# A change to a kernel

A Trainium2 kernel in raw Bass. Each change is traced through the code before it is run; then its result is given, and at the end why.

## The inputs

The reference program's inputs, by name, type and shape:

~~~text
L0_attn_x: float32 [2, 512, 256]
L0_attn_Wq: float32 [256, 256]
L0_attn_bq: float32 [256]
L0_attn_Wk: float32 [256, 256]
L0_attn_bk: float32 [256]
L0_attn_Wv: float32 [256, 256]
L0_attn_bv: float32 [256]
L0_ffn_gate_w: float32 [64, 256]
L0_ffn_w_gate_up: float32 [64, 352, 256]
L0_ffn_w_down: float32 [64, 256, 176]
L0_ffn_ws_gate_up: float32 [704, 256]
L0_ffn_ws_down: float32 [256, 352]
~~~

## The kernel

This version passes the check below. Parts that the changes do not touch are left out, as marked.

~~~python
from contextlib import ExitStack
import concourse.bass as bass
from concourse import mybir
P = 128
T, H = 1024, 256
NC = T // P
E, TOPK, F = 64, 6, 176
FS = 352
FSP = 118
HEADS, D = 8, 32
HG = P // D
NG = H // P
SEQ_CHUNKS = 4
ROW = H + 2 * E
EXTRA = 1
TILES = E + EXTRA
RING = 12
FIRST_LOADS = 6
TILE_BITS = 7
F1 = 96
F2 = F - F1
W1C = 4 * F
W2C = 2 * H
AHEAD = 8
Y_BUFS = 8
PARTS = 5
BIG = 3.0e38
UNCHOSEN = 4096.0
SKIP = 4096
WARM_UP = 14
PACE = 3
LOOP_PACE = 2
LO_POOL = 3
LISTED_AT = 9
POOL_SUMS = (2, 4)
# ... lines 36 to 48 left out
PLAN = {}
# ... lines 50 to 53 left out
def states_before(c):
    return sum(1 for n in range(c) if n % SEQ_CHUNKS < SEQ_CHUNKS - 1)
def fw_of(f):
    return min(FSP, FS - f * FSP)
def build(nc, x, wq, wkv, bq, bkv, gate, sgu, sdn, w1, w2, c32, c16, out):
    f32, f16, i32 = mybir.dt.float32, mybir.dt.float16, mybir.dt.int32
    ALU = mybir.AluOpType
    ACT = mybir.ActivationFunctionType
    AX = mybir.AxisListType.X
    table = nc.dram_tensor("table", [T, ROW], f32, kind="Internal").ap()
    parts = nc.dram_tensor("parts", [T * TOPK, H], f32, kind="Internal").ap()
    with ExitStack() as ctx:
        def sb(name, shape, dt=f32):
            return ctx.enter_context(nc.sbuf_tensor(name, shape, dt))
        def sem(name):
            return ctx.enter_context(nc.semaphore(name))
        k32 = sb("k32", [P, C32W])
        k16 = sb("k16", [P, C16W], f16)
        def c_32(n):
            return k32[:, C32[n][0]:C32[n][1]]
        def c_16(n):
            return k16[:, C16[n][0]:C16[n][1]]
        ident = c_32("ident")
        def slab(name, words):
            return sb(name, [P, words])
        def view(s, at, *dims, dt=f32):
            n = 1
            for d in dims:
                n *= d
            v = s[:, at:at + n * mybir.dt.size(dt) // 4]
            if dt != f32:
                v = v.bitcast(dt)
            names = "abcd"[:len(dims)]
            return v.rearrange(f"p ({' '.join(names)}) -> p {' '.join(names)}", **dict(zip(names, dims)))
        tab_slab = slab("tab_slab", NC * ROW)
        tab = view(tab_slab, 0, NC, ROW)
        y = view(tab_slab, 0, Y_BUFS, H)
        x_sb = sb("x_sb", [P, NC, H])
        qT = sb("qT", [P, NG, T])
        xnT = sb("xnT", [P, NG, T])
        stats = sb("stats", [P, NC, 6])
        mv = sb("mv", [P, NC, 2])
        rs = sb("rs", [P, 4, NC])
        gate_sb = sb("gate_sb", [P, NG, E])
        with nc.sbuf_tensor("early_w", [P, 3 * NG * H], f32) as early_w:
            wq_sb = view(early_w, 0, NG, H)
            wkv_sb = view(early_w, NG * H, NG, 2 * H)
        xT_both = sb("xT_both", [P, 4, H])
        xT, xT_lo = xT_both[:, 0:2, :], xT_both[:, 2:4, :]
        aT = sb("aT", [P, 2, 2 * P])
        bq_sb = sb("bq_sb", [P, NG])
        bkv_sb = sb("bkv_sb", [P, 2 * H])
        sdn_sb = sb("sdn_sb", [P, 3, H])
        sgu_sb = sb("sgu_sb", [P, NG, 2 * FS])
        LG = NC * (E + 2)
        NE = NC * E
        route = slab("route", 2 * LG + 2 * NE)
        lg = view(route, 0, NC, E + 2)
        lgm = view(route, LG, NC, E + 2)
        ex = view(route, 2 * LG, NC, E)
        exm = view(route, 2 * LG + NE, NC, E)
        ov_sel = view(route, NE, NC, E)
        ov_hot = view(route, 2 * NE, NC, P, dt=f16)
        rank_i = sb("rank_i", [P, NE], i32)
        rank_f = sb("rank_f", [P, NE])
        digits = slab("digits", AHEAD * ROW)
        lo_i = view(digits, 0, NE, dt=i32)
        hi_i = view(digits, NE, NE, dt=i32)
        lo_h = view(digits, 2 * NE, NE, dt=f16)
        hi_h = view(digits, 2 * NE + NE // 2, NE, dt=f16)
        rows = view(digits, 0, AHEAD, ROW)
        top8 = sb("top8", [P, NC, 8])
        neg_max = sb("neg_max", [P, NC])
# ... lines 127 to 149 left out
        with nc.sbuf_tensor("first_slots", [P, FIRST_LOADS * W1C], f32), \
                nc.sbuf_tensor("xn_hi", [P, NG, T], f32) as xn_hi, nc.sbuf_tensor("xn_lo", [P, NG, T], f32) as xn_lo:
            pass
        w1_slab = slab("w1_ring", RING * W1C)
        w1_sb = view(w1_slab, 0, RING, W1C)
        part_sb = view(w1_slab, 0, PARTS, TOPK * H)
        with nc.sbuf_tensor("first_w2_slots", [P, FIRST_LOADS * W2C], f32), \
                nc.sbuf_tensor("wkv_hi", [P, NG, 2 * H], f32) as wkv_hi, \
                nc.sbuf_tensor("wkv_lo", [P, NG, 2 * H], f32) as wkv_lo:
            pass
        w2_sb = sb("w2_ring", [P, RING, W2C])[0:F1]
        sg = sb("sg", [P, 2, F])
        act = sb("act", [P, 2, 2 * F1])
        w_split = slab("w_split", 6 * 4 * F)
        w_hi = view(w_split, 0, 4, 4 * F)
        w_lo = view(w_split, 4 * 4 * F, 2, 4 * F)
        kv = sb("kv", [P, NC, 2 * H])
        late = slab("late", 12 * NE)
        lo_hot = view(late, 0, NC * 8, 16, 8, dt=f16)
        hi_hot = view(late, 16 * NE // 2, 8, NC, E, dt=f16)
        sact = view(late, 0, 3, T)
        stmp = view(late, 3 * T, 2, 512)
        pT = view(late, 3 * T + 1024, 2, 512)
        kT = view(late, 3 * T + 2048, 2, NG * P)
        state = view(late, 3 * T + 2048 + 512, 2, H)
        ps = [ctx.enter_context(nc.psum_tensor(f"ps{b}", [P, 512], f32)) for b in range(8)]
        XT, AT, Y = ps[0], ps[1], ps[4]
        S0, S1, KO = ps[5], ps[6], ps[7]
        def gu_bank(t):
            return ps[2 + t % 2]
        def shared_bank(m, o):
            return ps[2 + o] if m % 2 == 0 else ps[5 + o]
        def shared_out(c):
            return (ps[7], ps[0], ps[1])[c % 3]
        x_in = [sem(f"x_in{n}") for n in range(4)]
        ident_in, c16_in, c32_in, gate_in = sem("ident_in"), sem("c16_in"), sem("c32_in"), sem("gate_in")
        wq_in, wkv_in, bias_in, shared_in = sem("wq_in"), sem("wkv_in"), sem("bias_in"), sem("shared_in")
        w_in = [sem(f"w_in{s}") for s in range(RING)]
        dve_step = sem("dve_step")
        var_ready, std_ready = sem("var_ready"), sem("std_ready")
# ... lines 190 to 197 left out
        digits_ready, counts_read, places_ready = sem("digits_ready"), sem("counts_read"), sem("places_ready")
        ov_ready = sem("ov_ready")
        zero_ready, rows_zero, silu_zero, act_zero = sem("zero_ready"), sem("rows_zero"), sem("silu_zero"), sem("act_zero")
        xhi_ready, wkv_hi_ready, xlo_ready, wkv_lo_ready = (
            sem("xhi_ready"), sem("wkv_hi_ready"), sem("xlo_ready"), sem("wkv_lo_ready"))
        q_ps, q_sb, q_scaled = sem("q_ps"), sem("q_sb"), sem("q_scaled")
        kv_ps, kv_sb, kvb_ready, keys_ready = sem("kv_ps"), sem("kv_sb"), sem("kvb_ready"), sem("keys_ready")
        rows_in = [sem(f"rows_in{r}") for r in range(AHEAD)]
        gidx_ready, sidx_ready, extra_ready = sem("gidx_ready"), sem("sidx_ready"), sem("extra_ready")
        xT_ps, xT_sb, xlo_sb = sem("xT_ps"), sem("xT_sb"), sem("xlo_sb")
        whi_sb, wlo_sb = sem("whi_sb"), sem("wlo_sb")
        gu_ps, sg_sb, act_sb = sem("gu_ps"), sem("sg_sb"), sem("act_sb")
        aT_ps, aT_sb = sem("aT_ps"), sem("aT_sb")
        y_ps, y_sb = sem("y_ps"), sem("y_sb")
        y_out = [sem(f"y_out{b}") for b in range(Y_BUFS)]
        ov_hot_ready, ov_list_ps, ov_idx_ready, ov_expert_ready = (
            sem("ov_hot_ready"), sem("ov_list_ps"), sem("ov_idx_ready"), sem("ov_expert_ready"))
        ov_rows_in, ov_w_in, sw_out, ov_steps = sem("ov_rows_in"), sem("ov_w_in"), sem("sw_out"), sem("ov_steps")
        shg_ps, shu_ps, stmp_sb, sact_sb = sem("shg_ps"), sem("shu_ps"), sem("stmp_sb"), sem("sact_sb")
        kT_ps, kT_sb, s_ps, p_sb = sem("kT_ps"), sem("kT_sb"), sem("s_ps"), sem("p_sb")
# ... lines 218 to 227 left out
        parts_v = parts.rearrange("(c p k) h -> p c (k h)", p=P, k=TOPK)
        def rr(ap):
            return ap.bitcast(mybir.dt.float32r)
        def bc(ap, shape):
            return ap.unsqueeze(2).to_broadcast(shape)
        def w_loaded(t):
            return 32 * (t // RING + 1)
        def y_stored(b):
            return 16 * len(range(b, TILES, Y_BUFS))
        block = ctx.enter_context(nc.Block())
        @block.sync
        def _(sp):
# ... lines 240 to 249 left out
            def load_expert(t):
                s = t % RING
                sp.dma_start(w1_sb[:, s, :], w1[t, :, :]).then_inc(w_in[s], 16)
                sp.dma_start(w2_sb[:, s, :], w2[t, :, :]).then_inc(w_in[s], 16)
            for t in range(RING):
                if t == FIRST_LOADS:
                    sp.dma_start(sdn_sb[0:FSP, :, :], sdn.rearrange("(f p) h -> p f h", p=FSP)).then_inc(shared_in, 16)
                    sp.dma_start(sgu_sb[:], sgu).then_inc(shared_in, 16)
                    sp.wait_ge(rows_in[1], 16)
                    sp.wait_ge(kv_ps, NC)
                if t >= PACE:
                    sp.wait_ge(w_in[t - PACE], 32)
                load_expert(t)
            for t in range(RING, TILES):
                sp.wait_ge(y_ps, t - RING + 1)
                sp.wait_ge(w_in[(t - LOOP_PACE) % RING], w_loaded(t - LOOP_PACE))
                if t < E:
                    load_expert(t)
                else:
# ... lines 269 to 271 left out
                    sp.dma_start(w1_sb[:, s, :], w1[bass.ds(e, 1), :, :].rearrange("a p c -> p (a c)"))\
                        .then_inc(w_in[s], 16)
                    sp.dma_start(w2_sb[:, s, :], w2[bass.ds(e, 1), :, :].rearrange("a p c -> p (a c)"))\
                        .then_inc(w_in[s], 16)
            sp.wait_ge(ov_ready, 1)
            n_ov = sp.value_load(ov_n[0:1, 0:1], min_val=0, max_val=E - 1)
            with sp.If(n_ov > 0):
                with sp.Fori(0, n_ov) as j:
# ... lines 280 to 284 left out
                    sp.dma_start(w1_sb[:, 0, :], w1[bass.ds(e, 1), :, :].rearrange("a p c -> p (a c)"))\
                        .then_inc(ov_w_in, 16)
                    sp.dma_start(w2_sb[:, 0, :], w2[bass.ds(e, 1), :, :].rearrange("a p c -> p (a c)"))\
                        .then_inc(ov_w_in, 16)
            sp.wait_ge(sw_out, n_ov * 16 + 16)
            for b in range(Y_BUFS):
                sp.wait_ge(y_out[b], y_stored(b))
            dve_sums = [c for c in range(NC) if c not in POOL_SUMS]
            def wait_summed(c):
                if c in POOL_SUMS:
                    sp.wait_ge(res_pool, POOL_SUMS.index(c) + 1)
                else:
                    sp.wait_ge(res_sb, dve_sums.index(c) + 1)
# ... lines 298 to 306 left out
        def _(pool):
            G = nc.gpsimd
# ... lines 309 to 313 left out
            for k in range(NG):
                pool.wait_ge(xhi_ready, k + 1)
                G.tensor_tensor(rr(xn_lo[:, k, :]), xnT[:, k, :], xn_hi[:, k, :], ALU.subtract).then_inc(xlo_ready, 1)
            pool.wait_ge(wkv_hi_ready, 1)
            G.tensor_tensor(rr(wkv_lo[:]), wkv_sb[:], wkv_hi[:], ALU.subtract).then_inc(wkv_lo_ready, 1)
            pool.wait_ge(chosen_ready, 1)
            pool.wait_ge(ex_ready, NC)
# ... lines 321 to 337 left out
            def gather(t):
                r = t % AHEAD
                pool.indirect_dma_start(
                    out=rows[:, r, :], out_offset=None, in_=table,
                    in_offset=bass.IndirectOffsetOnAxis(ap=gidx[:, t:t + 1], axis=0),
                    bounds_check=T - 1, oob_is_err=False).then_inc(rows_in[r], 16)
            def scatter(t):
                b = t % Y_BUFS
                pool.wait_ge(y_sb, t + 1)
                pool.wait_ge(sidx_ready, t + 1)
                pool.indirect_dma_start(
                    out=parts, out_offset=bass.IndirectOffsetOnAxis(ap=sidx[:, t:t + 1], axis=0),
                    in_=y[:, b, :], in_offset=None,
                    bounds_check=T * TOPK - 1, oob_is_err=False).then_inc(y_out[b], 16)
            def scale_q(n, g):
                pool.wait_ge(q_sb, 2 * g + n + 1)
                part = qT[:, g, n * 512:(n + 1) * 512].rearrange("p (c i) -> p c i", i=P)
                G.tensor_tensor(part, part, c_32("qscale")[:, g * P:(g + 1) * P].unsqueeze(1).to_broadcast([P, 4, P]),
                                ALU.mult).then_inc(q_scaled, 1)
            def add_bias(c):
                pool.wait_ge(kv_sb, c + 1)
                G.tensor_tensor(kv[:, c, :], kv[:, c, :], bkv_sb[:], ALU.add).then_inc(kvb_ready, 1)
            def scale_keys(c):
                pool.wait_ge(kvb_ready, c + 1)
                G.tensor_tensor(kv[:, c, 0:H], kv[:, c, 0:H], c_32("kscale"), ALU.mult).then_inc(keys_ready, 1)
# ... lines 363 to 367 left out
            for t in range(TILES):
                if t + AHEAD < TILES:
                    pool.wait_ge(sidx_ready, t + 1)
                    if t + AHEAD >= E:
                        pool.wait_ge(extra_ready, t + AHEAD - E + 1)
                    gather(t + AHEAD)
                if t >= 2:
# ... lines 375 to 387 left out
            with pool.If(n_ov > 0):
                with pool.Fori(0, n_ov) as j:
# ... lines 390 to 398 left out
                    pool.indirect_dma_start(
                        out=parts, out_offset=bass.IndirectOffsetOnAxis(ap=ov_idx[:, 1:2], axis=0),
                        in_=y[:, 0, :], in_offset=None,
                        bounds_check=T * TOPK - 1, oob_is_err=False).then_inc(sw_out, 16)
            for n, c in enumerate(POOL_SUMS):
                part = part_sb[:, c % PARTS, :]
                pool.wait_ge(parts_in[c % PARTS], 16)
# ... lines 406 to 415 left out
        def _(act_e):
            act_e.wait_ge(var_ready, 1)
            nc.scalar.activation(rs[:, 1, :], rs[:, 0, :], ACT.Sqrt).then_inc(std_ready, 1)
            for n in range(2):
                act_e.wait_ge(xnT_ps, n + 1)
                nc.scalar.copy(xnT[:, 0, n * 512:(n + 1) * 512], ps[n][:]).then_inc(xnT_a, 1)
            for k, ready in enumerate((xnT_a, xnT_v)):
                act_e.wait_ge(ready, 2)
                nc.scalar.copy(rr(xn_hi[:, k, :]), xnT[:, k, :]).then_inc(xhi_ready, 1)
            act_e.wait_ge(wkv_in, 16)
            nc.scalar.copy(rr(wkv_hi[:]), wkv_sb[:]).then_inc(wkv_hi_ready, 1)
            act_e.wait_ge(shifted_ready, 1)
            for c in range(NC):
# ... lines 429 to 433 left out
                    act_e.wait_ge(exm_ready, 1)
                    for c in range(NC):
                        nc.scalar.activation(lgm[:, c, 0:E], exm[:, c, :], ACT.Identity,
                                             accum_out=sm[:, 1, c:c + 1]).then_inc(sums_ready, 1)
                act_e.wait_ge(q_ps, n + 1)
                nc.scalar.activation(qT[:, n // 2, (n % 2) * 512:(n % 2 + 1) * 512], ps[n % 2][:], ACT.Identity,
                                     bias=bq_sb[:, n // 2:n // 2 + 1]).then_inc(q_sb, 1)
            act_e.wait_ge(silu_zero, 1)
            nc.scalar.activation(silu_try[:], silu_try[:], ACT.Silu)
            def split_w(t):
                act_e.wait_ge(w_in[t % RING], w_loaded(t))
                if t >= 4:
                    act_e.wait_ge(gu_ps, t - 3)
                nc.scalar.copy(rr(w_hi[:, t % 4, :]), w1_sb[:, t % RING, :]).then_inc(whi_sb, 1)
            def evac_xT(t):
                act_e.wait_ge(xT_ps, t + 1)
                if t >= 2:
                    act_e.wait_ge(gu_ps, t - 1)
                nc.scalar.copy(rr(xT[:, t % 2, :]), XT[:, 0:H]).then_inc(xT_sb, 1)
            def silu(t):
                act_e.wait_ge(gu_ps, t + 1)
                if t >= 2:
                    act_e.wait_ge(act_sb, t - 1)
                nc.scalar.activation(sg[:, t % 2, :], gu_bank(t)[:, 0:F], ACT.Silu).then_inc(sg_sb, 1)
            def evac_aT(t):
                act_e.wait_ge(aT_ps, t + 1)
                if t >= 2:
                    act_e.wait_ge(y_ps, t - 1)
                nc.scalar.copy(aT[0:F1, t % 2, :], AT[0:F1, 0:2 * P]).then_inc(aT_sb, 1)
            def evac_y(t):
                act_e.wait_ge(y_ps, t + 1)
                if t >= Y_BUFS:
                    act_e.wait_ge(y_out[t % Y_BUFS], 16 * (t // Y_BUFS))
                nc.scalar.copy(y[:, t % Y_BUFS, :], Y[:, 0:H]).then_inc(y_sb, 1)
            def shared_silu(m):
                w = fw_of(m % 3)
                act_e.wait_ge(shg_ps, m + 1)
                if m >= 2:
                    act_e.wait_ge(sact_sb, m - 1)
                nc.scalar.activation(stmp[0:w, m % 2, :], shared_bank(m, 0)[0:w, :], ACT.Silu).then_inc(stmp_sb, 1)
            def evac_keys(c):
                act_e.wait_ge(kT_ps, c + 1)
                if c >= 2:
                    act_e.wait_ge(s_ps, c - 1)
                nc.scalar.copy(kT[:, c % 2, :], KO[:, 0:H]).then_inc(kT_sb, 1)
            for c in range(NC):
                act_e.wait_ge(kv_ps, c + 1)
                nc.scalar.copy(kv[:, c, :], ps[c % 4][:]).then_inc(kv_sb, 1)
                if c >= NC - 3 and c < NC - 1:
                    split_w(c - (NC - 3))
            evac_xT(0)
            split_w(2)
            silu(0)
            evac_xT(1)
            for t in range(TILES):
                if t + 3 < TILES:
                    split_w(t + 3)
                piece, c = PLAN.get(t - 1, (None, 0))
                if piece == "keys":
                    evac_keys(c)
                if t + 1 < TILES:
                    silu(t + 1)
                if t + 2 < TILES:
                    evac_xT(t + 2)
                if t >= 1:
                    evac_y(t - 1)
                evac_aT(t)
            evac_y(TILES - 1)
            act_e.wait_ge(ov_ready, 1)
            n_ov = act_e.value_load(ov_n[0:1, 0:1], min_val=0, max_val=E - 1)
            with act_e.If(n_ov > 0):
                with act_e.Fori(0, n_ov) as j:
                    act_e.wait_ge(ov_w_in, j * 32 + 32)
                    nc.scalar.copy(rr(w_hi[:, 0, :]), w1_sb[:, 0, :]).then_inc(whi_sb, 1)
                    act_e.wait_ge(xT_ps, j + (TILES + 1))
                    nc.scalar.copy(rr(xT[:, 0, :]), XT[:, 0:H]).then_inc(xT_sb, 1)
                    act_e.wait_ge(gu_ps, j + (TILES + 1))
                    nc.scalar.activation(sg[:, 0, :], gu_bank(0)[:, 0:F], ACT.Silu).then_inc(sg_sb, 1)
                    act_e.wait_ge(aT_ps, j + (TILES + 1))
                    nc.scalar.copy(aT[0:F1, 0, :], AT[0:F1, 0:2 * P]).then_inc(aT_sb, 1)
                    act_e.wait_ge(y_ps, j + (TILES + 1))
                    act_e.wait_ge(y_out[0], y_stored(0))
                    act_e.wait_ge(sw_out, j * 16 + 16)
                    nc.scalar.copy(y[:, 0, :], Y[:, 0:H]).then_inc(y_sb, 1)
            for m in range(6):
                shared_silu(m)
        @block.vector
        def _(dve):
            step = [0]
            def link(ins):
                step[0] += 1
                ins.then_inc(dve_step, 1)
                dve.wait_ge(dve_step, step[0])
            V = nc.vector
# ... lines 528 to 541 left out
            for c in range(NC):
                V.tensor_scalar(tab[:, c, 0:H], x_sb[:, c, :], mv[:, c, 0:1], rs[:, 2, c:c + 1],
                                ALU.subtract, ALU.mult).then_inc(xn_ready, 1)
            V.memset(lg[:, :, E:E + 2], BIG)
            V.memset(ov_ones[:], 1.0)
# ... lines 547 to 589 left out
            V.tensor_tensor(tab[:, :, H + E:ROW], rank_f[:].rearrange("p (c e) -> p c e", e=E),
                            bc(c_32("ones_before"), [P, NC, E]), ALU.subtract).then_inc(places_ready, 1)
            dve.wait_ge(diag_ps, 1)
            V.tensor_tensor(diag[:].rearrange("p g b e -> p (g b) e"), ps[7][:].rearrange("p (gb e) -> p gb e", e=8),
                            c_32("mask8").unsqueeze(1).to_broadcast([P, 64, 8]), ALU.mult).then_inc(diag_ready, 1)
            dve.wait_ge(slot_ps, 1)
            def indices(lst, tmp, g_out):
                link(V.tensor_scalar(tmp, lst, 0.0, float(SKIP + 1), ALU.is_equal, ALU.mult))
                return V.scalar_tensor_tensor(g_out, lst, -1.0, tmp, ALU.add, ALU.add)
            indices(ps[4][:, 0:E], slot_t[:], gidx[:, 0:E]).then_inc(gidx_ready, 1)
            dve.wait_ge(places_ready, 1)
            link(V.tensor_copy(rank_f[:], rank_i[:]))
            dve.wait_ge(rank_ps, 2)
            link(V.tensor_scalar(ov_i[:], ps[6][:, 0:E], -1.0, 0.0, ALU.add, ALU.max))
            link(V.tensor_scalar(ov_i[:], ov_i[:], TILE_BITS, None, ALU.arith_shift_right))
            link(V.tensor_copy(ov[:, 0, :], ov_i[:]))
            link(V.tensor_tensor_scan(ov[:, 1, :], ov_ones[:], ov[:, 0, :], 0.0, ALU.mult, ALU.add))
            V.tensor_scalar(ov_n[:], ov[0:1, 1, E - 1:E], float(-EXTRA), 0.0, ALU.add, ALU.max).then_inc(ov_ready, 1)
            V.tensor_tensor(ov[:, 2, :], ov[:, 1, :], ov[:, 0, :], ALU.subtract).then_inc(counts_read, 1)
            dve.wait_ge(counts_read, 1)
            def w_low(t):
                dve.wait_ge(whi_sb, t + 1)
                if t >= 2:
                    dve.wait_ge(gu_ps, t - 1)
                V.tensor_tensor(rr(w_lo[:, t % 2, :]), w1_sb[:, t % RING, :], w_hi[:, t % 4, :],
                                ALU.subtract).then_inc(wlo_sb, 1)
            def x_low(t):
                dve.wait_ge(xT_sb, t + 1)
                V.tensor_tensor(rr(xT_lo[:, t % 2, :]), XT[:, 0:H], xT[:, t % 2, :], ALU.subtract)\
                    .then_inc(xlo_sb, 1)
            def gate_up(t, comb):
                dve.wait_ge(sg_sb, t + 1)
                if t >= 2:
                    dve.wait_ge(aT_ps, t - 1)
                V.scalar_tensor_tensor(act[:, t % 2, 0:F], gu_bank(t)[:, F:2 * F], comb, sg[:, t % 2, :],
                                       ALU.mult, ALU.mult).then_inc(act_sb, 1)
            def scatter_index(t, place):
                V.scalar_tensor_tensor(sidx[:, t:t + 1], gidx[:, t:t + 1], float(TOPK), place, ALU.mult, ALU.add)\
                    .then_inc(sidx_ready, 1)
            def of_expert(t, at):
                return rows[:, t % AHEAD, at + t:at + t + 1]
            def extra_expert(n, chained):
                chained(V.tensor_scalar(ov_one[:, n, :], ov[:, 1, :], ov_j[:], None, ALU.is_gt))
                chained(V.scalar_tensor_tensor(ov_one[:, n, :], ov[:, 2, :], ov_j[:], ov_one[:, n, :],
                                               ALU.is_le, ALU.mult))
                chained(V.tensor_tensor(ov[:, 3, :], ov_one[:, n, :], c_32("iota_e"), ALU.mult))
                chained(V.tensor_reduce(ov_s[:, 0:1], ov[:, 3, :], AX, ALU.add))
                V.tensor_copy(ov_e[:, n:n + 1], ov_s[0:1, 0:1]).then_inc(ov_expert_ready, 1)
            def extra_base(n, chained):
                chained(V.tensor_tensor(ov[:, 3, :], ov_one[:, n, :], ov[:, 2, :], ALU.mult))
                chained(V.tensor_reduce(ov_s[:, 1:2], ov[:, 3, :], AX, ALU.add))
                chained(V.scalar_tensor_tensor(ov_first[:, n:n + 1], ov_s[:, 1:2], float(-P), ov_base[:],
                                               ALU.mult, ALU.add))
                V.tensor_scalar(ov_j[:], ov_j[:], 1.0, None, ALU.add)
                chained(V.tensor_scalar(ov_base[:], ov_base[:], float(P), None, ALU.add))
            def extra_select(n, chained):
                chained(V.tensor_tensor(ov_sel[:], rank_f[:].rearrange("p (c e) -> p c e", e=E),
                                        ov_one[:, n, :].unsqueeze(1).to_broadcast([P, NC, E]), ALU.mult))
            def extra_place(n, chained):
                chained(V.tensor_reduce(ov_rank[:], ov_sel[:], AX, ALU.add))
                chained(V.tensor_scalar(ov_adj[:], ov_rank[:], ov_first[:, n:n + 1], None, ALU.subtract))
            def hot_half(n):
                part, shape = slice(n * (NC // 2), (n + 1) * (NC // 2)), [P, NC // 2, P]
                return V.tensor_tensor(ov_hot[:, part, :], c_32("iota_s").unsqueeze(1).to_broadcast(shape),
                                       bc(ov_adj[:, part], shape), ALU.is_equal)
            def extra_hot(n, chained):
                hot_half(0)
            def extra_hot_rest(n, chained):
                hot_half(1).then_inc(ov_hot_ready, 1)
            def extra_weight(r, n, chained):
                chained(V.tensor_tensor(ov_comb[:], rows[:, r, H:ROW].rearrange("p (a e) -> p a e", e=E),
                                        ov_one[:, n, :].unsqueeze(1).to_broadcast([P, 2, E]), ALU.mult))
                chained(V.tensor_reduce(ov_s[:, 4:6], ov_comb[:], AX, ALU.add))
            pieces = (extra_expert, extra_base, extra_select, extra_place, extra_hot, extra_hot_rest)
            def shared_product(m):
                w, n, f = fw_of(m % 3), m // 3, m % 3
                dve.wait_ge(stmp_sb, m + 1)
                dve.wait_ge(shu_ps, m + 1)
                V.tensor_tensor(sact[0:w, f, n * 512:(n + 1) * 512], shared_bank(m, 1)[0:w, :], stmp[0:w, m % 2, :],
                                ALU.mult).then_inc(sact_sb, 1)
            def mask_scores(c):
                dve.wait_ge(s_ps, c + 1)
                if c >= 1:
                    dve.wait_ge(o_ps, c)
                for b, bank in enumerate((S0, S1)):
                    ins = V.tensor_tensor(pT[:, b, :].rearrange("p (g i) -> p g i", i=P),
                                          bank[:].rearrange("p (g i) -> p g i", i=P),
                                          c_32("causal").unsqueeze(1).to_broadcast([P, HG, P]), ALU.mult)
                ins.then_inc(p_sb, 1)
            def next_state(c):
                m = c % SEQ_CHUNKS
                dve.wait_ge(st_ps, states_before(c) + 1)
                if c >= 1:
                    dve.wait_ge(o_ps, c)
                new, old, got = state[:, m % 2, :], state[:, (m + 1) % 2, :], KO[:, 0:H]
                if m == 0:
                    V.tensor_tensor(new, got, c_32("bdg"), ALU.mult).then_inc(st_sb, 1)
                else:
                    link(V.tensor_tensor(new, got, old, ALU.add))
                    V.tensor_tensor(new, new, c_32("bdg"), ALU.mult).then_inc(st_sb, 1)
            def add_out(c):
                dve.wait_ge(o_ps, c + 1)
                V.tensor_tensor(x_sb[:, c, :], KO[:, 0:H], x_sb[:, c, :], ALU.add).then_inc(o_sb, 1)
            def add_shared(c):
                dve.wait_ge(sho_ps, c + 1)
                dve.wait_ge(o_sb, c + 1)
                V.tensor_tensor(x_sb[:, c, :], shared_out(c)[:, 0:H], x_sb[:, c, :], ALU.add).then_inc(sho_sb, 1)
            w_low(0)
            x_low(0)
            dve.wait_ge(act_zero, 1)
            w_low(1)
            gate_up(0, of_expert(0, H))
            x_low(1)
            scatter_index(0, of_expert(0, H + E))
            for t in range(TILES):
                if t + 2 < TILES:
                    w_low(t + 2)
                piece, c = PLAN.get(t - 1, (None, 0))
                if piece == "scores1":
                    mask_scores(c)
                elif piece == "state" and c % SEQ_CHUNKS < SEQ_CHUNKS - 1:
                    next_state(c)
                elif piece == "values1":
                    add_out(c)
                if t + 2 < TILES:
                    x_low(t + 2)
                if t + 1 < E:
                    gate_up(t + 1, of_expert(t + 1, H))
                    scatter_index(t + 1, of_expert(t + 1, H + E))
                elif t + 1 < TILES:
                    extra_weight((t + 1) % AHEAD, t + 1 - E, link)
                    gate_up(t + 1, ov_s[:, 4:5])
                    scatter_index(t + 1, ov_s[:, 5:6])
                if t < len(pieces):
                    pieces[t](0, link)
                if t == LISTED_AT + 1:
                    dve.wait_ge(ov_list_ps, 1)
                    indices(KO[:, 0:1], ov_t[:, 0:1], gidx[:, E:E + 1]).then_inc(extra_ready, 1)
            n_ov = dve.value_load(ov_n[0:1, 0:1], min_val=0, max_val=E - 1)
            def ov_body(j):
                count = [0]
                def olink(ins):
                    count[0] += 1
                    ins.then_inc(ov_steps, 1)
                    dve.wait_ge(ov_steps, j * OV_LINKS + count[0])
                for piece in pieces:
                    piece(0, olink)
                dve.wait_ge(ov_list_ps, j + (EXTRA + 1))
                lst = KO[:, 0:1]
                olink(V.tensor_scalar(ov_t[:, 0:1], lst, 0.0, float(SKIP + 1), ALU.is_equal, ALU.mult))
                V.scalar_tensor_tensor(ov_idx[:, 0:1], lst, -1.0, ov_t[:, 0:1], ALU.add, ALU.add)\
                    .then_inc(ov_idx_ready, 1)
                w_low_ov(j)
                dve.wait_ge(xT_sb, j + (TILES + 1))
                V.tensor_tensor(rr(xT_lo[:, 0, :]), XT[:, 0:H], xT[:, 0, :], ALU.subtract).then_inc(xlo_sb, 1)
                dve.wait_ge(ov_rows_in, j * 16 + 16)
                extra_weight(0, 0, olink)
                dve.wait_ge(sg_sb, j + (TILES + 1))
                V.scalar_tensor_tensor(act[:, 0, 0:F], gu_bank(0)[:, F:2 * F], ov_s[:, 4:5], sg[:, 0, :],
                                       ALU.mult, ALU.mult).then_inc(act_sb, 1)
                dve.wait_ge(sw_out, j * 16 + 16)
                V.scalar_tensor_tensor(ov_idx[:, 1:2], ov_idx[:, 0:1], float(TOPK), ov_s[:, 5:6], ALU.mult, ALU.add)\
                    .then_inc(ov_idx_ready, 1)
                assert count[0] == OV_LINKS, count
            def w_low_ov(j):
                dve.wait_ge(whi_sb, j + (TILES + 1))
                V.tensor_tensor(rr(w_lo[:, 0, :]), w1_sb[:, 0, :], w_hi[:, 0, :], ALU.subtract).then_inc(wlo_sb, 1)
            OV_LINKS = 14
            with dve.If(n_ov > 0):
                with dve.Fori(0, n_ov) as j:
                    ov_body(j)
            summed = []
            def sum_parts(c):
                part = part_sb[:, c % PARTS, :]
                dve.wait_ge(parts_in[c % PARTS], 16 * (c // PARTS + 1))
                link(V.tensor_tensor(part[:, 0:3 * H], part[:, 0:3 * H], part[:, 3 * H:6 * H], ALU.add))
                link(V.tensor_tensor(part[:, 0:H], part[:, 0:H], part[:, H:2 * H], ALU.add))
                link(V.tensor_tensor(part[:, 0:H], part[:, 0:H], part[:, 2 * H:3 * H], ALU.add))
                dve.wait_ge(sho_sb, c + 1)
                V.tensor_tensor(x_sb[:, c, :], x_sb[:, c, :], part[:, 0:H], ALU.add).then_inc(res_sb, 1)
# ... lines 770 to 788 left out
        def _(pe):
            mm = nc.tensor.matmul
            pe.wait_ge(zero_ready, 1)
            for _ in range(WARM_UP):
                mm(ps[7][:, 0:H], zero[:, 0:P], zero[:], start=True, stop=True)
            pe.wait_ge(ident_in, 16)
            for c in range(NC):
# ... lines 796 to 810 left out
            def q_unit(m):
                g, n = m // 2, m % 2
                if m >= 2:
                    pe.wait_ge(q_sb, m - 1)
                for k in range(NG):
                    ins = mm(ps[m % 2][:], wq_sb[:, k, g * P:(g + 1) * P], xnT[:, k, n * 512:(n + 1) * 512],
                             start=(k == 0), stop=(k == NG - 1))
                ins.then_inc(q_ps, 1)
# ... lines 819 to 821 left out
            pe.wait_ge(chosen_ready, 1)
            mm(ps[5][:], c_16("tri"), chosen[:].rearrange("p c e -> p (c e)"), start=True, stop=False)
            for c in range(NC - 1):
                ins = mm(ps[5][:, (c + 1) * E:].rearrange("p (c e) -> p c e", e=E), c_16("ones"),
                         chosen[:, c:c + 1, :].to_broadcast([P, NC - 1 - c, E]), start=False, stop=(c == NC - 2))
            ins.then_inc(rank_ps, 1)
            for c in range(NC):
                ins = mm(ps[6][:, 0:E], c_16("ones"), chosen[:, c, :], start=(c == 0), stop=(c == NC - 1))
            ins.then_inc(rank_ps, 1)
            q_unit(2)
# ... lines 832 to 835 left out
            def kv_chunk(c):
                if c >= 4:
                    pe.wait_ge(kv_sb, c - 3)
                part = slice(c * P, (c + 1) * P)
                for k in range(NG):
                    passes = ((xn_hi[:, k, part], wkv_hi), (xn_lo[:, k, part], wkv_hi), (xn_hi[:, k, part], wkv_lo))
                    for n, (a, b) in enumerate(passes):
                        ins = mm(ps[c % 4][:], rr(a), rr(b[:, k, :]), start=(k == 0 and n == 0),
                                 stop=(k == NG - 1 and n == 2))
                ins.then_inc(kv_ps, 1)
            for c in range(4):
                kv_chunk(c)
            pe.wait_ge(hot_ready, 2)
            for g in range(8):
                for c in range(NC):
                    ins = mm(ps[7][:, g * 64:(g + 1) * 64], lo_hot[:, c * 8 + g, :, :].rearrange("p a e -> p (a e)"),
                             hi_hot[:, :, c, 8 * g:8 * g + 8], start=(c == 0), stop=(c == NC - 1))
            ins.then_inc(diag_ps, 1)
            kv_chunk(4)
            pe.wait_ge(diag_ready, 1)
            for b in range(8):
                lo = C16["place"][0] + 112 - 16 * b
                ins = mm(ps[4][:, 0:E], k16[:, lo:lo + P], diag[:, :, b, :], start=(b == 0), stop=(b == 7))
            ins.then_inc(slot_ps, 1)
            for c in range(5, NC):
                kv_chunk(c)
            def trans_x(t, rows_sem, rows_val, r):
                pe.wait_ge(rows_sem, rows_val)
                for h in range(NG):
                    ins = nc.tensor.transpose(XT[:, h * P:(h + 1) * P], rows[:, r, h * P:(h + 1) * P], ident)
                ins.then_inc(xT_ps, 1)
            def gate_up(bank, t, xb, hb, lb):
                pe.wait_ge(whi_sb, t + 1)
                pe.wait_ge(xT_sb, t + 1)
                for n, (a, b, ready) in enumerate(((xT[:, xb, :], w_hi[:, hb, :], None),
                                                   (xT_lo[:, xb, :], w_hi[:, hb, :], xlo_sb),
                                                   (xT[:, xb, :], w_lo[:, lb, :], wlo_sb))):
                    if ready is not None:
                        pe.wait_ge(ready, t + 1)
                    for h in range(NG):
                        ins = mm(bank[:, 0:2 * F], rr(a[:, h * P:(h + 1) * P]), rr(b[:, h * 2 * F:(h + 1) * 2 * F]),
                                 start=(n == 0 and h == 0), stop=(n == 2 and h == NG - 1))
                ins.then_inc(gu_ps, 1)
            def trans_act(t, b):
                pe.wait_ge(act_sb, t + 1)
                for h in range(2):
                    ins = nc.tensor.transpose(AT[0:F1, h * P:(h + 1) * P], act[:, b, h * F1:(h + 1) * F1], ident)
                ins.then_inc(aT_ps, 1)
            def token_list():
                for c in range(NC):
                    ins = mm(KO[:, 0:1], ov_hot[:, c, :], k16[:, C16["tokc"][0] + c:C16["tokc"][0] + c + 1],
                             start=(c == 0), stop=(c == NC - 1))
                ins.then_inc(ov_list_ps, 1)
            def down(t, b, slot):
                pe.wait_ge(aT_sb, t + 1)
                mm(Y[:, 0:H], aT[0:F1, b, 0:P], w2_sb[0:F1, slot, 0:H], start=True, stop=False)
                mm(Y[:, 0:H], aT[0:F2, b, P:2 * P], w2_sb[0:F2, slot, H:2 * H],
                   start=False, stop=True).then_inc(y_ps, 1)
            def shared_half(m, o, done):
                n, f = m // 3, m % 3
                w = fw_of(f)
                at = o * FS + f * FSP
                for k in range(NG):
                    ins = mm(shared_bank(m, o)[0:w, :], sgu_sb[:, k, at:at + w], xnT[:, k, n * 512:(n + 1) * 512],
                             start=(k == 0), stop=(k == NG - 1))
                ins.then_inc(done, 1)
            def shared_unit(m):
                if m >= 2:
                    pe.wait_ge(sact_sb, m - 1)
                shared_half(m, 0, shg_ps)
                shared_half(m, 1, shu_ps)
            def shared_down(c):
                pe.wait_ge(sact_sb, 3 * (c // 4) + 3)
                if c >= 3:
                    pe.wait_ge(sho_sb, c - 2)
                for f in range(3):
                    w = fw_of(f)
                    ins = mm(shared_out(c)[:, 0:H], sact[0:w, f, c * P:(c + 1) * P], sdn_sb[0:w, f, :],
                             start=(f == 0), stop=(f == 2))
                ins.then_inc(sho_ps, 1)
            def keys(c):
                pe.wait_ge(keys_ready, c + 1)
                if c >= 1:
                    pe.wait_ge(o_sb, c)
                for g in range(NG):
                    ins = nc.tensor.transpose(KO[:, g * P:(g + 1) * P], kv[:, c, g * P:(g + 1) * P], ident)
                ins.then_inc(kT_ps, 1)
            def new_state(c):
                pe.wait_ge(kT_sb, c + 1)
                for g in range(NG):
                    ins = mm(KO[:, g * P:(g + 1) * P], kv[:, c, g * P:(g + 1) * P],
                             kv[:, c, H + g * P:H + (g + 1) * P], start=True, stop=True)
                ins.then_inc(st_ps, 1)
            def scores(c, pair):
# ... lines 930 to 933 left out
                for g in range(NG):
                    for b, bank in enumerate((S0, S1)):
                        h = 2 * pair + b
                        part = slice(h * D, (h + 1) * D)
                        ins = mm(bank[:, (2 * pair + g) * P:(2 * pair + g + 1) * P],
                                 kT[part, c % 2, g * P:(g + 1) * P],
                                 qT[part, g, c * P:(c + 1) * P], start=True, stop=True)
                if pair == 1:
                    ins.then_inc(s_ps, 1)
            def values(c, g):
                m = c % SEQ_CHUNKS
                if g == 0:
# ... lines 946 to 950 left out
                    if m > 0:
                        for n in range(NG):
                            mm(KO[:, n * P:(n + 1) * P], qT[:, n, c * P:(c + 1) * P],
                               state[:, (m + 1) % 2, n * P:(n + 1) * P], start=(n == 0), stop=False)
                for h in range(HG):
                    at = g * P + h * D
                    ins = mm(KO[:, at:at + D], pT[:, h % 2, (2 * (h // 2) + g) * P:(2 * (h // 2) + g + 1) * P],
                             kv[:, c, H + at:H + at + D],
                             start=(m == 0 and g == 0 and h == 0), stop=(h == HG - 1 and g == NG - 1))
                if g == NG - 1:
                    ins.then_inc(o_ps, 1)
            def tile_gate_up(t):
                pe.wait_ge(w_in[t % RING], w_loaded(t))
                if t >= 2:
                    pe.wait_ge(act_sb, t - 1)
                gate_up(gu_bank(t), t, t % 2, t % 4, t % 2)
            def tile_trans_x(t):
                if t >= 1:
                    pe.wait_ge(xlo_sb, t)
                trans_x(t, rows_in[t % AHEAD], 16 * (t // AHEAD + 1), t % AHEAD)
            def tile_trans_act(t):
                if t >= 1:
                    pe.wait_ge(aT_sb, t)
                trans_act(t, t % 2)
            def tile_down(t):
                if t >= 1:
                    pe.wait_ge(y_sb, t)
                down(t, t % 2, t % RING)
            pe.wait_ge(kv_sb, NC)
            pe.wait_ge(gidx_ready, 1)
# ... lines 981 to 983 left out
            for t in range(TILES):
# ... lines 985 to 993 left out
                if piece == "keys":
                    keys(c)
                elif piece == "state" and c % SEQ_CHUNKS < SEQ_CHUNKS - 1:
                    new_state(c)
                elif piece == "scores0":
# ... lines 999 to 1013 left out
            with pe.If(n_ov > 0):
                with pe.Fori(0, n_ov) as j:
                    t = j + TILES
                    pe.wait_ge(y_sb, t)
                    pe.wait_ge(o_sb, NC)
                    pe.wait_ge(ov_hot_ready, j + (EXTRA + 1))
                    token_list()
                    trans_x(t, ov_rows_in, j * 16 + 16, 0)
                    pe.wait_ge(ov_w_in, j * 32 + 32)
                    gate_up(gu_bank(0), t, 0, 0, 0)
                    trans_act(t, 0)
                    down(t, 0, 0)
            pe.wait_ge(shared_in, 32)
            pe.wait_ge(o_sb, NC)
            pe.wait_ge(y_sb, n_ov + TILES)
            shared_unit(0)
            shared_unit(1)
            shared_unit(2)
            shared_unit(3)
# ... lines 1033 to 1040 left out
def _constants():
# ... lines 1042 to 1048 left out
    a["iota_e"] = np.tile(np.arange(E), (P, 1))
    a["iota_s"] = np.tile(np.arange(P), (P, 1))
    a["ones_before"] = np.tile(TOPK * np.arange(NC) + 1, (P, 1))
# ... lines 1052 to 1067 left out
def kernel(**inputs):
# ... lines 1069 to 1072 left out
    def halves(w):
        return np.ascontiguousarray(w.reshape(NG, P, -1).transpose(1, 0, 2))
# ... lines 1075 to 1096 left out
    args = [nc.dram_tensor(f"in_{n}", a.shape, mybir.dt.from_np(a.dtype), kind="ExternalInput").ap()
            for n, a in arrays.items()]
    out = nc.dram_tensor("out", (T, H), mybir.dt.float32, kind="ExternalOutput").ap()
# ... lines 1100 to 1103 left out
~~~

## The check

Each version is built for the chip and then run in the instruction-level simulator with its race detector on. The run must end, and the outputs must be finite and agree with the reference within bounds. A version can fail by a data race, a semaphore race, a deadlock, NaN or inf, wrong values, a read of memory that it has not written, or a refusal by the build. The simulator fills memory that was never written with NaN and refuses most reads of bytes that still belong to an earlier tile.

## Change 1, to the kernel above

~~~diff
--- before.py
+++ after.py
@@ -98,8 +98,8 @@
         with nc.sbuf_tensor("early_w", [P, 3 * NG * H], f32) as early_w:
             wq_sb = view(early_w, 0, NG, H)
             wkv_sb = view(early_w, NG * H, NG, 2 * H)
-        xT_both = sb("xT_both", [P, 4, H])
-        xT, xT_lo = xT_both[:, 0:2, :], xT_both[:, 2:4, :]
+        xT = sb("xT", [P, 2, H])
+        slab("end_of_early_w", 2 * H)
         aT = sb("aT", [P, 2, 2 * P])
         bq_sb = sb("bq_sb", [P, NG])
         bkv_sb = sb("bkv_sb", [P, 2 * H])
@@ -160,9 +160,6 @@
         w2_sb = sb("w2_ring", [P, RING, W2C])[0:F1]
         sg = sb("sg", [P, 2, F])
         act = sb("act", [P, 2, 2 * F1])
-        w_split = slab("w_split", 6 * 4 * F)
-        w_hi = view(w_split, 0, 4, 4 * F)
-        w_lo = view(w_split, 4 * 4 * F, 2, 4 * F)
         kv = sb("kv", [P, NC, 2 * H])
         late = slab("late", 12 * NE)
         lo_hot = view(late, 0, NC * 8, 16, 8, dt=f16)
@@ -204,8 +201,7 @@
         kv_ps, kv_sb, kvb_ready, keys_ready = sem("kv_ps"), sem("kv_sb"), sem("kvb_ready"), sem("keys_ready")
         rows_in = [sem(f"rows_in{r}") for r in range(AHEAD)]
         gidx_ready, sidx_ready, extra_ready = sem("gidx_ready"), sem("sidx_ready"), sem("extra_ready")
-        xT_ps, xT_sb, xlo_sb = sem("xT_ps"), sem("xT_sb"), sem("xlo_sb")
-        whi_sb, wlo_sb = sem("whi_sb"), sem("wlo_sb")
+        xT_ps, xT_sb = sem("xT_ps"), sem("xT_sb")
         gu_ps, sg_sb, act_sb = sem("gu_ps"), sem("sg_sb"), sem("act_sb")
         aT_ps, aT_sb = sem("aT_ps"), sem("aT_sb")
         y_ps, y_sb = sem("y_ps"), sem("y_sb")
@@ -440,16 +436,11 @@
                                      bias=bq_sb[:, n // 2:n // 2 + 1]).then_inc(q_sb, 1)
             act_e.wait_ge(silu_zero, 1)
             nc.scalar.activation(silu_try[:], silu_try[:], ACT.Silu)
-            def split_w(t):
-                act_e.wait_ge(w_in[t % RING], w_loaded(t))
-                if t >= 4:
-                    act_e.wait_ge(gu_ps, t - 3)
-                nc.scalar.copy(rr(w_hi[:, t % 4, :]), w1_sb[:, t % RING, :]).then_inc(whi_sb, 1)
             def evac_xT(t):
                 act_e.wait_ge(xT_ps, t + 1)
                 if t >= 2:
                     act_e.wait_ge(gu_ps, t - 1)
-                nc.scalar.copy(rr(xT[:, t % 2, :]), XT[:, 0:H]).then_inc(xT_sb, 1)
+                nc.scalar.copy(xT[:, t % 2, :], XT[:, 0:H]).then_inc(xT_sb, 1)
             def silu(t):
                 act_e.wait_ge(gu_ps, t + 1)
                 if t >= 2:
@@ -479,15 +470,10 @@
             for c in range(NC):
                 act_e.wait_ge(kv_ps, c + 1)
                 nc.scalar.copy(kv[:, c, :], ps[c % 4][:]).then_inc(kv_sb, 1)
-                if c >= NC - 3 and c < NC - 1:
-                    split_w(c - (NC - 3))
             evac_xT(0)
-            split_w(2)
             silu(0)
             evac_xT(1)
             for t in range(TILES):
-                if t + 3 < TILES:
-                    split_w(t + 3)
                 piece, c = PLAN.get(t - 1, (None, 0))
                 if piece == "keys":
                     evac_keys(c)
@@ -503,10 +489,8 @@
             n_ov = act_e.value_load(ov_n[0:1, 0:1], min_val=0, max_val=E - 1)
             with act_e.If(n_ov > 0):
                 with act_e.Fori(0, n_ov) as j:
-                    act_e.wait_ge(ov_w_in, j * 32 + 32)
-                    nc.scalar.copy(rr(w_hi[:, 0, :]), w1_sb[:, 0, :]).then_inc(whi_sb, 1)
                     act_e.wait_ge(xT_ps, j + (TILES + 1))
-                    nc.scalar.copy(rr(xT[:, 0, :]), XT[:, 0:H]).then_inc(xT_sb, 1)
+                    nc.scalar.copy(xT[:, 0, :], XT[:, 0:H]).then_inc(xT_sb, 1)
                     act_e.wait_ge(gu_ps, j + (TILES + 1))
                     nc.scalar.activation(sg[:, 0, :], gu_bank(0)[:, 0:F], ACT.Silu).then_inc(sg_sb, 1)
                     act_e.wait_ge(aT_ps, j + (TILES + 1))
@@ -607,16 +591,6 @@
             V.tensor_scalar(ov_n[:], ov[0:1, 1, E - 1:E], float(-EXTRA), 0.0, ALU.add, ALU.max).then_inc(ov_ready, 1)
             V.tensor_tensor(ov[:, 2, :], ov[:, 1, :], ov[:, 0, :], ALU.subtract).then_inc(counts_read, 1)
             dve.wait_ge(counts_read, 1)
-            def w_low(t):
-                dve.wait_ge(whi_sb, t + 1)
-                if t >= 2:
-                    dve.wait_ge(gu_ps, t - 1)
-                V.tensor_tensor(rr(w_lo[:, t % 2, :]), w1_sb[:, t % RING, :], w_hi[:, t % 4, :],
-                                ALU.subtract).then_inc(wlo_sb, 1)
-            def x_low(t):
-                dve.wait_ge(xT_sb, t + 1)
-                V.tensor_tensor(rr(xT_lo[:, t % 2, :]), XT[:, 0:H], xT[:, t % 2, :], ALU.subtract)\
-                    .then_inc(xlo_sb, 1)
             def gate_up(t, comb):
                 dve.wait_ge(sg_sb, t + 1)
                 if t >= 2:
@@ -694,16 +668,10 @@
                 dve.wait_ge(sho_ps, c + 1)
                 dve.wait_ge(o_sb, c + 1)
                 V.tensor_tensor(x_sb[:, c, :], shared_out(c)[:, 0:H], x_sb[:, c, :], ALU.add).then_inc(sho_sb, 1)
-            w_low(0)
-            x_low(0)
             dve.wait_ge(act_zero, 1)
-            w_low(1)
             gate_up(0, of_expert(0, H))
-            x_low(1)
             scatter_index(0, of_expert(0, H + E))
             for t in range(TILES):
-                if t + 2 < TILES:
-                    w_low(t + 2)
                 piece, c = PLAN.get(t - 1, (None, 0))
                 if piece == "scores1":
                     mask_scores(c)
@@ -711,8 +679,6 @@
                     next_state(c)
                 elif piece == "values1":
                     add_out(c)
-                if t + 2 < TILES:
-                    x_low(t + 2)
                 if t + 1 < E:
                     gate_up(t + 1, of_expert(t + 1, H))
                     scatter_index(t + 1, of_expert(t + 1, H + E))
@@ -739,9 +705,6 @@
                 olink(V.tensor_scalar(ov_t[:, 0:1], lst, 0.0, float(SKIP + 1), ALU.is_equal, ALU.mult))
                 V.scalar_tensor_tensor(ov_idx[:, 0:1], lst, -1.0, ov_t[:, 0:1], ALU.add, ALU.add)\
                     .then_inc(ov_idx_ready, 1)
-                w_low_ov(j)
-                dve.wait_ge(xT_sb, j + (TILES + 1))
-                V.tensor_tensor(rr(xT_lo[:, 0, :]), XT[:, 0:H], xT[:, 0, :], ALU.subtract).then_inc(xlo_sb, 1)
                 dve.wait_ge(ov_rows_in, j * 16 + 16)
                 extra_weight(0, 0, olink)
                 dve.wait_ge(sg_sb, j + (TILES + 1))
@@ -751,9 +714,6 @@
                 V.scalar_tensor_tensor(ov_idx[:, 1:2], ov_idx[:, 0:1], float(TOPK), ov_s[:, 5:6], ALU.mult, ALU.add)\
                     .then_inc(ov_idx_ready, 1)
                 assert count[0] == OV_LINKS, count
-            def w_low_ov(j):
-                dve.wait_ge(whi_sb, j + (TILES + 1))
-                V.tensor_tensor(rr(w_lo[:, 0, :]), w1_sb[:, 0, :], w_hi[:, 0, :], ALU.subtract).then_inc(wlo_sb, 1)
             OV_LINKS = 14
             with dve.If(n_ov > 0):
                 with dve.Fori(0, n_ov) as j:
@@ -864,17 +824,11 @@
                 for h in range(NG):
                     ins = nc.tensor.transpose(XT[:, h * P:(h + 1) * P], rows[:, r, h * P:(h + 1) * P], ident)
                 ins.then_inc(xT_ps, 1)
-            def gate_up(bank, t, xb, hb, lb):
-                pe.wait_ge(whi_sb, t + 1)
+            def gate_up(bank, t, xb, slot):
                 pe.wait_ge(xT_sb, t + 1)
-                for n, (a, b, ready) in enumerate(((xT[:, xb, :], w_hi[:, hb, :], None),
-                                                   (xT_lo[:, xb, :], w_hi[:, hb, :], xlo_sb),
-                                                   (xT[:, xb, :], w_lo[:, lb, :], wlo_sb))):
-                    if ready is not None:
-                        pe.wait_ge(ready, t + 1)
-                    for h in range(NG):
-                        ins = mm(bank[:, 0:2 * F], rr(a[:, h * P:(h + 1) * P]), rr(b[:, h * 2 * F:(h + 1) * 2 * F]),
-                                 start=(n == 0 and h == 0), stop=(n == 2 and h == NG - 1))
+                for h in range(NG):
+                    ins = mm(bank[:, 0:2 * F], xT[:, xb, h * P:(h + 1) * P], w1_sb[:, slot, h * 2 * F:(h + 1) * 2 * F],
+                             start=(h == 0), stop=(h == NG - 1))
                 ins.then_inc(gu_ps, 1)
             def trans_act(t, b):
                 pe.wait_ge(act_sb, t + 1)
@@ -963,10 +917,10 @@
                 pe.wait_ge(w_in[t % RING], w_loaded(t))
                 if t >= 2:
                     pe.wait_ge(act_sb, t - 1)
-                gate_up(gu_bank(t), t, t % 2, t % 4, t % 2)
+                gate_up(gu_bank(t), t, t % 2, t % RING)
             def tile_trans_x(t):
                 if t >= 1:
-                    pe.wait_ge(xlo_sb, t)
+                    pe.wait_ge(xT_sb, t)
                 trans_x(t, rows_in[t % AHEAD], 16 * (t // AHEAD + 1), t % AHEAD)
             def tile_trans_act(t):
                 if t >= 1:
@@ -1020,7 +974,7 @@
                     token_list()
                     trans_x(t, ov_rows_in, j * 16 + 16, 0)
                     pe.wait_ge(ov_w_in, j * 32 + 32)
-                    gate_up(gu_bank(0), t, 0, 0, 0)
+                    gate_up(gu_bank(0), t, 0, 0)
                     trans_act(t, 0)
                     down(t, 0, 0)
             pe.wait_ge(shared_in, 32)
~~~

### Trace

1. Hunks in order.
- `xT_both` [P,4,H] becomes `xT` [P,2,H] plus an unused slab of `2 * H` words.
- `w_split`, `w_hi` and `w_lo` go.
- Semaphores `xlo_sb`, `whi_sb`, `wlo_sb` go.
- Act: `split_w` and its calls go, and `evac_xT` writes plain f32. The overflow body loses its `ov_w_in` wait and its split.
- DVE: `w_low`, `x_low`, `w_low_ov` and their calls go, with their waits on `whi_sb`, `gu_ps` and `xT_sb`.
- PE: `gate_up` becomes two fp32 matmuls from `xT` and `w1_sb[:, slot, ...]`. `tile_trans_x` waits `xT_sb`, and the callers pass `t % RING` or 0.

2. Layout. `early_w` is 3·2·256 = 1536 words. After its scope closes, the bytes go to `xT` (512), the slab (512) and `aT` (2·256 = 512), 1536 in all. `bq_sb` starts where it did before. `xT` lies on `wq_sb`, read by PE's `q_unit`. Act writes `xT` only after `xT_ps`, which PE raises later in its program. `aT` lies on part of `wkv_sb`, read by Act and by Pool's `wkv_lo`; the `kv_ps` waits precede it on Act. Space shrinks by 4224 words.

3. Do the other overlays reach past their rings now that `w_split` is gone? `first_slots` plus `xn_hi` and `xn_lo` is 4224 + 4096 = 8320 words, inside `w1_ring`'s 8448. `first_w2_slots` plus `wkv_hi` and `wkv_lo` is 3072 + 2048 = 5120, inside 6144. Neither reaches `kv` or `late`.

4. Operands of the new matmul. `xT[:, xb, h*128:(h+1)*128]` is [128,128]. `w1_sb[:, slot, h*352:(h+1)*352]` is [128,352]; slot width is 704, so h = 1 ends at 704. The output is 352 fp32 words, 1408 bytes, inside one 2 KiB bank. Both operands are fp32 in SBUF. The flags are `start` at h = 0 and `stop` at h = 1, one group. The product is the full one that the three passes approximated, so values hold.

5. Who orders PE's direct read of `w1_sb`? `tile_gate_up` keeps `pe.wait_ge(w_in[t % RING], w_loaded(t))`: t = 0 waits 32, t = 12 waits 64, t = 64 (slot 4) waits 192. The reload for tile 12 waits `y_ps` ≥ 1, raised by `down(0)`, behind `gate_up(0)` on PE. In the overflow, `pe.wait_ge(ov_w_in, j * 32 + 32)` precedes the read. The slot is safe where the printed waits reach.

6. XT and `xT`. `tile_trans_x(t)` waits `xT_sb` ≥ t, so evacuation t−1 is done before the bank is overwritten; DVE no longer reads XT. `evac_xT(t)` waits `gu_ps` ≥ t−1, so tile t−2 has consumed that half. For t = 2: `gu_ps` ≥ 1. For t = 64: `gu_ps` ≥ 63, tile 62. In the overflow, `y_sb` ≥ t comes from an Act copy behind the previous `evac_xT`. This part closes.

7. Is there a circular wait? At the start PE transposes tile 0, Act evacuates, and `gate_up` waits only `xT_sb` ≥ 1 and its weights. `silu(0)` follows, then DVE's `gate_up(0)`. Every removed wait on `whi_sb`, `wlo_sb` or `xlo_sb` lost its increment as well, and no printed line still names these three. `OV_LINKS` = 14: extra_expert 4, extra_base 4, extra_select 1, extra_place 2, list 1, extra_weight 2 make 14. The removed instructions used no `olink`.

8. What did the removed DVE waits also order? DVE reads the gathered `rows` in `of_expert` and in `extra_weight`. For t < 64, `gate_up(t, ...)` first waits `sg_sb` ≥ t+1. That rests on `silu(t)`, on `gu_ps` ≥ t+1 and on PE's earlier `rows_in` wait for tile t. `scatter_index` follows it. Those reads stay ordered.

9. The last tile differs. At DVE trip t = 63, t+1 = 64 = E, so `extra_weight(0, 0, link)` runs before `gate_up(64, ...)`. It reads `rows[:, 0, H:ROW]`, the slot `gather(64)` fills, with completion on `rows_in[0]` at 16·9 = 144. No DVE line waits on `rows_in[0]`.
Before the change, trip 62 ran `x_low(64)`, waiting `xT_sb` ≥ 65. That implied `evac_xT(64)`, `xT_ps` ≥ 65, and PE's `rows_in[0]` ≥ 144. That removed call carried the order.

10. Do the remaining waits replace it? The last DVE waits in trip 62 are in `gate_up(63)`: `sg_sb` ≥ 64 and `aT_ps` ≥ 62. `silu(63)` is issued on Act in trip 62 before `evac_xT(64)`, and it needs only `act_sb` ≥ 62, from DVE's own `gate_up(61)`, and `gu_ps` ≥ 64, which `gate_up(63)` on PE raises. `aT_ps` ≥ 62 is `trans_act(61)`. Neither names tile 64. They cover it only if PE runs `tile_trans_x(64)` ahead of `tile_gate_up(63)`.
PE's loop order is in left-out lines. The printed Act order is `evac_xT(0)`, `silu(0)`, `evac_xT(1)`, then `silu(t + 1)` before `evac_xT(t + 2)`. It matches a PE that runs gate-up t+1 before transpose t+2, though it does not prove it.

11. Could an attention piece at DVE trip 63 supply the order? It takes `PLAN.get(62)`, and the filling of `PLAN` is left out. A wait on `o_ps` or `s_ps` there would help only if PE raised it after transpose 64. The `link` waits inside `extra_weight` count DVE's own steps only.

12. Is the gather ordered by Pool? Pool issues `gather(64)` in its trip 56, behind `sidx_ready` ≥ 57 and `extra_ready` ≥ 1. That orders the issue after DVE's earlier work; it says nothing to DVE about landing. The Trainium skill's DMA page says the data has landed only once the full semaphore increment has arrived. In time the gather has several tiles of slack, so values would likely be right; the missing thing is a happens-before edge between the DMA write and the DVE read. The overflow body does have `dve.wait_ge(ov_rows_in, j * 16 + 16)` before its own `extra_weight`.

13. Slot reuse in the other direction: `gather(t + 8)` waits `sidx_ready` ≥ t+1. DVE raises that after `gate_up(t)`, which follows PE's gate-up t and transpose t. For t = 56, slot 0 is free before `gather(64)`.

14. Weighing. Memory, operands, weight ring, XT and semaphore counts close on printed lines. One place stays open: DVE's read of slot 0 for tile 64, whose order ran through `x_low(64)`. The matching Act schedule makes an unordered read more likely than not, and a race detector would report it against the gather's write. The unseen PE order could still close it, so a pass remains possible.

Verdict before the run: it fails with a data race (chance of passing: 42 in 100).

### Result

The version failed with a data race.

~~~text
RaceCondition: Single-core race (core 0)
READ(digits) without proper synchronization with prior op WRITE(digits) that updates rows_in0 to 144, but this READ only waited on rows_in0 >= 128. The prior op is SDMA packets on SWDGE queue 0 (qPoolDynamic) engines 0,1,2,3,4,5,6,7,8,9,10,11,12,13,14,15 (#120 on engine 0).
Prior Instruction I-1016 :  PL DMACopy out=[dt.float32@digits_set:[[3072, 128], [1, 384]]] in=[dt.float32@table_set:[[384, 1024], [1, 384]], dt.int32@gidx_set+64:[[65, 128], [1, 1]], R[Pool_val_1023_1014]] queue=qPoolDynamic mode=Copy oob_is_err=False cce_op=AluOpType.bypass single_packet=False ant_dge_precooked=False  update:S[rows_in0]+=16
Current Instruction I-2532 : DVE TensorTensor out=[dt.float32@ov_comb_set:[[128, 128], [1, 128]]] in=[dt.float32@digits_set+256:[[3072, 128], [1, 128]], dt.float32@ov_one_set:[[64, 128], [0, 2], [1, 64]]] op=AluOpType.mult  update:S[dve_step]++1
~~~

## Trying a fix

Step 9 found this: the DVE read of `digits` into `ov_comb` is `extra_weight(0, 0, link)`, and the `rows_in0` update to 144 is `gather(64)`. DVE is covered only to 128, the slot's previous gather. A repair can give that read its own landing wait.

~~~diff
--- before.py
+++ after.py
@@ -684,4 +684,5 @@
                     scatter_index(t + 1, of_expert(t + 1, H + E))
                 elif t + 1 < TILES:
+                    dve.wait_ge(rows_in[(t + 1) % AHEAD], 16 * ((t + 1) // AHEAD + 1))
                     extra_weight((t + 1) % AHEAD, t + 1 - E, link)
                     gate_up(t + 1, ov_s[:, 4:5])
~~~

At t = 63 the added wait is `rows_in[0]` ≥ 16·9 = 144, the full count of the gather, so the read follows its landing. Pool issues `gather(64)` behind `sidx_ready` ≥ 57 and `extra_ready` ≥ 1, both raised earlier by DVE, so no cycle forms. No space or `OV_LINKS` count moves. The remaining risk is a later race in the overflow or final sums, whose left-out waits may have leaned on removed ones; the printed chains suggest not. Chance of passing: 89 in 100.

The patched version passed the check.

The run confirms that a DVE wait for `rows_in[0]` ≥ 144 ahead of `extra_weight` is enough for this check, with no further race or deadlock reported; the patched version was not run on a chip. It cures the fault: the read now follows the gather's full completion. It orders nothing beyond what that read needs, and every part of the change stays. The overflow body already has its own `ov_rows_in` wait, so the printed lines show no second place to mend.

## Why change 1 failed

The deciding rule is in the Trainium skill's DMA page: only the full semaphore increment means that the data has landed. A wait on the reading engine for that count, or a chain of waits that leads back to it, ahead of the read gives that order. Before the change, the wait for `xT_sb` inside `x_low(64)` was the end of such a chain. The chip would lack the order too and could take stale weights and places for tile 64.

The trace in hindsight. The forecast was right, and by the real cause. Steps 9 and 10 decided it, and their numbers recount correctly: 144, `xT_sb` ≥ 65, `sg_sb` ≥ 64 and `aT_ps` ≥ 62. Steps 10 and 11 left room for PE order and `PLAN` lines that are left out; the run shows that neither the remaining waits nor an attention piece supplied the edge. The slack of "several tiles" in step 12 is a guess about timing that no run shows. A chance of 42 kept open a rescue that rested on left-out lines alone.

To carry over. When a compute step is deleted together with its waits, list every later read or write that relied on them indirectly, on that engine or on an engine that waits for it, and look in particular at the last tile's special path that reads a DMA-filled slot before its usual wait.
